# A change to a kernel

A Trainium2 kernel in raw Bass. Each change is traced through the code before it is run; then its result is given, and at the end why.

## The inputs

From the reference program:

~~~python
kernel_name = 'mk_vit_tower_postln_d2_tok_img768_r4_b79022'
~~~

The reference program's inputs, by name, type and shape:

~~~text
x: float32 [32, 3, 96, 96]
L0_tok_W: float32 [768, 192]
L0_tok_b: float32 [192]
L0_tok_positions: float32 [1, 192, 14, 14]
L0_tok_cls_embedding: float32 [1, 1, 192]
L0_attn_qkv_w: float32 [576, 192]
L0_attn_qkv_b: float32 [576]
L0_attn_ln_g: float32 [192]
L0_attn_ln_b: float32 [192]
L0_ffn_ln1_w: float32 [192]
L0_ffn_ln2_w: float32 [192]
L0_ffn_c_attn_w: float32 [576, 192]
L0_ffn_c_proj_w: float32 [192, 192]
L0_ffn_w_g: float32 [8, 192]
L0_ffn_c_fc: float32 [8, 192, 768]
L0_ffn_c_proj_e: float32 [8, 768, 192]
L1_attn_scale: float32 [12]
L1_attn_w_qkv: float32 [576, 192]
L1_attn_w_proj: float32 [192, 192]
L1_attn_b_proj: float32 [192]
L1_ffn_attn_q: float32 [4, 192, 768]
L1_ffn_attn_k: float32 [4, 192, 768]
L1_ffn_attn_v: float32 [4, 192, 768]
L1_ffn_attn_o: float32 [4, 768, 192]
L1_ffn_ffn_wi: float32 [4, 192, 768]
L1_ffn_ffn_wo: float32 [4, 768, 192]
L1_ffn_ln1: float32 [4, 192]
L1_ffn_ln2: float32 [4, 192]
L1_ffn_ln_f: float32 [192]
L1_ffn_rel_emb: float32 [32, 12]
L1_ffn_gate_w: float32 [2, 192, 8]
L1_ffn_moe_w1: float32 [2, 8, 192, 768]
L1_ffn_moe_w2: float32 [2, 8, 768, 192]
~~~

## The kernel

This version passes the check below. Parts that the changes do not touch are left out, as marked.

~~~python
from contextlib import ExitStack
import numpy as np
import concourse.bass as bass
from concourse import mybir
ALU = mybir.AluOpType
# ... lines 6 to 11 stand in the diff
B, CIN, IMGSZ, PATCH = 32, 3, 96, 16
GRID = IMGSZ // PATCH
NTOK = GRID * GRID + 1
C = 192
KC = C // 2
H = 12
IPG = 3
TG = IPG * NTOK
G = -(-B // IPG)
T = G * TG
T_REAL = B * NTOK
PD = CIN * PATCH * PATCH
PCH = PD // 128
F = 768
FC = F // 128
E = 8
TOP_K = 2
CAP = TOP_K * T_REAL // E
CAP += CAP % 2
LAYERS = 4
MOE_LAYERS = (1, 3)
NEG = -1.0e30
# ... lines 34 to 40 stand in the diff
class Att:
    def __init__(self, a):
        self.a = a
        self.t5 = a >= T5
        self.d = T5_D if self.t5 else SMALL_D
        self.rows = 64 if self.t5 else 32
        self.per_chunk = 128 // self.rows
        self.chunks = H // self.per_chunk
        self.items = self.chunks // 3
        self.proj = a != NEIGH
        self.pe_mask = not self.t5
        self.och = 128 if self.t5 else KC
# ... lines 53 to 60 left out
def stages():
    out = [("att", 0), ("att", 1), ("ffn", 0), ("att", 2)]
    for l in range(LAYERS):
        out += [("att", T5 + l), ("ffn", 1 + l)]
    return out
def ffn_runs(f):
    if f == 0:
        return list(range(E))
# ... lines 69 to 74 stand in the diff
        return [[("Q", g, j)] for j in range(s.items)] + [[("K", g, j)] for j in range(s.items)] + \
               [[("V", g, j)] for j in range(s.items)]
    out = []
# ... lines 78 to 86 left out
    for n in range(units + 3):
        g, u = divmod(n, 4)
        if u == 0:
# ... lines 90 to 99 left out
            if a in (NEIGH, DIAG) and g >= 3:
                fill.append([("N2", g - 3)])
            if g + 2 < G:
                fill.append([("A", g + 2)])
            count, given, gap = len(fill), 0, 0
# ... lines 105 to 110 stand in the diff
            steps.append([("PT", (n - 2) // 4, (n - 2) % 4)])
        if 3 <= n:
            steps.append([("PV", (n - 3) // 4, (n - 3) % 4)])
# ... lines 114 to 129 left out
    last = [G - 2, G - 1] if s.proj else []
    if s.proj and ("Y", G - 2) in out:
        last = [G - 1]
# ... lines 133 to 137 left out
def ffn_order(f):
    out = []
    runs = ffn_runs(f)
# ... lines 141 to 180 stand in the diff
                turned[key] = len(turned)
            if step[0] in ("TOK", "Y", "N2") or (st == ("att", NEIGH) and step[0] == "PV" and step[2] == 3) \
                    or (step[0] == "D" and step[1] == len(ffn_runs(st[1])) - 1):
# ... lines 184 to 198 stand in the diff
GAIN = {("att", 1): 0, ("ffn", 0): 1}
for _l in range(LAYERS):
    GAIN[("att", T5 + _l)] = 2 + 2 * _l
    GAIN[("ffn", 1 + _l)] = 3 + 2 * _l
NGAIN = 2 + 2 * LAYERS
WG = {0: 0, 2: 1, 4: 2}
QK_SMALL = 4 * 32 * 3
AWB_W = 4 * 2 * QK_SMALL + 2 * C
# ... lines 207 to 213 stand in the diff
            return ctx.enter_context(nc.sbuf_tensor(name, shape, dt))
        def ps(name, shape):
            return ctx.enter_context(nc.psum_tensor(name, shape, F32))
        def sem(name):
# ... lines 218 to 249 stand in the diff
        mv = sb("mv", [TG, NORM_RING, 2])
        var = sb("var", [TG, NORM_RING])
        rs = sb("rs", [TG, NORM_RING])
# ... lines 253 to 262 left out
        hot1 = sb("hot1", [TG, G, E])
        hot2 = sb("hot2", [TG, G, E])
        both = sb("both", [TG, G, E])
        cnt = sb("cnt", [TG, 2, G, E])
        cw = sb("cw", [TG, G, E])
        onesr = sb("onesr", [1, 2])
        ps_turn = ps("ps_turn", [128, 512])
        ps_proj = ps("ps_proj", [128, 2, 512])
        ps_score = ps("ps_score", [128, 2, 512])
        ps_pt = ps("ps_pt", [128, 512])
        ps_o = ps("ps_o", [128, 2, 512])
# ... lines 274 to 280 stand in the diff
        norm_done = sem("norm_done")
        pool_step = sem("pool_step")
        turn_full = sem("turn_full")
        xt_ready = sem("xt_ready")
        proj_full = sem("proj_full")
        proj_taken = [sem(f"proj_taken{i}") for i in range(2)]
        score_full = sem("score_full")
        score_taken = [sem(f"score_taken{i}") for i in range(2)]
        shifted = sem("shifted")
        prob_ready = sem("prob_ready")
        pt_full = sem("pt_full")
        pt_taken = sem("pt_taken")
        o_full = sem("o_full")
        o_ready = sem("o_ready")
        gap_ready = sem("gap_ready")
        egap_ready = sem("egap_ready")
        hot_ready = sem("hot_ready")
        gate_ready = sem("gate_ready")
        out_done = sem("out_done")
        dve_step = sem("dve_step")
        ident = const[:, K_IDENT:K_IDENT + TG]
        band = const[:, K_BAND:K_BAND + TG]
# ... lines 303 to 323 stand in the diff
                sp.dma_start(dst, src).then_inc(const_in, 16)
            def load_patch(g):
                if g >= PATCH_RING:
# ... lines 327 to 366 stand in the diff
            def proj_bank(key):
                n = PROJ[key]
                if n >= 2:
                    pe.wait_ge(proj_taken[n % 2], n // 2)
                return ps_proj[:, n % 2, :]
            def proj_out(key):
                n = PROJ[key]
                pe.wait_ge(proj_taken[n % 2], n // 2 + 1)
# ... lines 375 to 379 left out
            def turn(st, g):
                n = TURNED[(st, "A", g)]
                pe.wait_ge(norm_done, READY[(st, g)] + 1)
# ... lines 383 to 388 stand in the diff
                    for c in range(2):
                        last = pe.matmul(ps_turn[0:KC, (2 + c) * TG:(3 + c) * TG], src[:, g, c * KC:(c + 1) * KC],
                                         band, start=True, stop=True)
                last.then_inc(turn_full, 1)
            def att_step(st, step):
# ... lines 394 to 396 left out
                par = g % 2
# ... lines 398 to 400 left out
                elif kind == "TOK":
                    bank = proj_bank(key)
                    pe.wait_ge(patch_in[g % PATCH_RING], 16 * (g // PATCH_RING + 1))
# ... lines 404 to 406 left out
                    last.then_inc(proj_full, 1)
                elif kind in ("Q", "K"):
                    j = step[2]
                    bank = proj_bank(key)
                    pe.wait_ge(xt_ready, TURNED[(st, "A", g)] + 1)
# ... lines 412 to 427 stand in the diff
                                             stop=(n == len(terms) - 1))
                    last.then_inc(proj_full, 1)
                elif kind == "V":
                    j = step[2]
# ... lines 432 to 442 stand in the diff
                    u = step[2]
                    bank = score_bank(key)
                    if u == 0:
# ... lines 446 to 455 left out
                    last.then_inc(score_full, 1)
# ... lines 457 to 465 left out
                elif kind == "PV":
# ... lines 467 to 471 left out
                    for i, (c, p) in enumerate(s.heads(u)):
                        h = s.head(c, p)
                        at = (h % 6) * (s.d + 1)
                        last = pe.matmul(ps_o[0:TG, h // 6, at:at + s.d + 1], probt[:, u % 2, i, :], v[:, (a * G + g) % 3, h, :],
                                         start=True, stop=True, skip_group_check=True)
                    if u == 3:
                        last.then_inc(o_full, 1)
                elif kind == "OT":
# ... lines 480 to 483 left out
                    for i in range(n):
                        m = j * n + i
                        last = pe.transpose(bank[0:s.och, i * TG:(i + 1) * TG],
                                            o[:, par, m * s.och:(m + 1) * s.och], ident)
                    last.then_inc(proj_full, 1)
                elif kind == "Y":
                    bank = proj_bank(key)
# ... lines 491 to 499 stand in the diff
                    last.then_inc(proj_full, 1)
            def ffn_step(st, step):
                f = st[1]
                kind = step[0]
                key = (st, *step)
                if kind == "A":
                    turn(st, step[1])
                elif kind == "L":
# ... lines 508 to 516 stand in the diff
                    pe.wait_ge(hot_ready, 1)
                    rhs = both[:].rearrange("p g e -> p (g e)")
                    pe.matmul(bank[0:TG, 0:G * E], before_m, rhs, start=True, stop=True)
                    pe.matmul(bank[0:TG, G * E:2 * G * E], ones_m, rhs, start=True, stop=True).then_inc(score_full, 1)
                elif kind == "U":
                    _, k, b, m = step
                    r = RUN0[f] + k
# ... lines 524 to 560 stand in the diff
                    (att_step if st[0] == "att" else ffn_step)(st, step)
        @block.scalar
        def _(act):
            def take_proj(key):
                n = PROJ[key]
                act.wait_ge(proj_full, n + 1)
                return ps_proj[:, n % 2, :], proj_taken[n % 2]
# ... lines 568 to 579 stand in the diff
                                              ps_turn[0:KC, 2 * TG:4 * TG].rearrange("p (c n) -> p c n", c=2), ACT.Copy)
                last.then_inc(xt_ready, 1)
            act.wait_ge(const_in, 16 * NCONST)
            act.wait_ge(setup_done, 1)
            gates = 0
            for st in stages():
                for step in order(st):
# ... lines 587 to 590 left out
                    elif kind in ("Q", "K"):
                        bank, taken = take_proj(key)
                        j = step[2]
                        dst = qt if kind == "Q" else kt
                        act.activation(dst[:, step[1] % 2, 3 * j:3 * j + 3, :],
                                       bank[:, 0:3 * TG].rearrange("p (c n) -> p c n", c=3), ACT.Copy).then_inc(taken, 1)
                    elif kind == "E":
                        _, g, u = step
                        a = st[1]
                        n = SCORE[(st, "S", g, u)]
                        if ATTS[a].t5:
                            act.wait_ge(shifted, unit(a - T5, g, u) + 1)
                        else:
                            act.wait_ge(score_taken[n % 2], n // 2 + 1)
                        act.activation(prob[:, unit(a, g, u) % 3, :, :], prob[:, unit(a, g, u) % 3, :, :], ACT.Exp).then_inc(prob_ready, 1)
                    elif kind == "PT":
                        _, g, u = step
                        act.wait_ge(pt_full, unit(st[1], g, u) + 1)
                        act.activation(probt[:, u % 2, :, :], ps_pt[0:TG, 0:3 * TG].rearrange("p (c n) -> p c n", c=3),
                                       ACT.Copy).then_inc(pt_taken, 1)
                    elif kind == "OT":
                        bank, taken = take_proj(key)
                        _, g, j = step
                        s = ATTS[st[1]]
                        n = s.ochunks // s.items
                        act.activation(ot[0:s.och, g % 2, j * n:(j + 1) * n, :],
                                       bank[0:s.och, 0:n * TG].rearrange("p (c n) -> p c n", c=n),
                                       ACT.Copy).then_inc(taken, 1)
                    elif kind == "GATE":
                        gates += 1
                        act.wait_ge(gap_ready, gates)
                        act.activation(egap[:], gap[:], ACT.Exp).then_inc(egap_ready, 1)
# ... lines 623 to 632 stand in the diff
            def link(ins):
                steps[0] += 1
                ins.then_inc(pool_step, 1)
                pool.wait_ge(pool_step, steps[0])
            pool.wait_ge(const_in, 16 * NCONST)
            pool.wait_ge(setup_done, 1)
            for (st, kind, g), n in NORMS.items():
                m = n % NORM_RING
                v, r, t = var[:, m:m + 1], rs[:, m:m + 1], tmp[:, 0:1]
                pool.wait_ge(stats_ready, n + 1)
                for _ in range(3):
                    link(pool.tensor_tensor(t, r, r, ALU.mult))
# ... lines 645 to 651 stand in the diff
                    return pool.tensor_scalar(dst, src, r, None, ALU.mult)
                if kind == "TOK":
                    link(centred(xng, xg))
                    link(pool.tensor_tensor(xng, xng, row[:, R_LNG, :], ALU.mult))
# ... lines 656 to 668 left out
                elif st == ("att", CAUSAL):
                    last = centred(xng, xg)
                elif st == ("ffn", LAYERS):
                    link(scaled(xng, xg))
                    link(pool.tensor_tensor(xng, xng, row[:, R_LNF, :], ALU.mult))
# ... lines 674 to 679 stand in the diff
            steps = [0]
            def link(ins):
                steps[0] += 1
                ins.then_inc(dve_step, 1)
                dve.wait_ge(dve_step, steps[0])
            def tell(ins, which, value):
                ins.then_inc(which, 1)
                dve.wait_ge(which, value)
# ... lines 688 to 706 left out
            def take_proj(key):
                n = PROJ[key]
                dve.wait_ge(proj_full, n + 1)
                return ps_proj[:, n % 2, :], proj_taken[n % 2], n // 2 + 1
            def take_score(key):
                n = SCORE[key]
                dve.wait_ge(score_full, n + 1)
                return ps_score[:, n % 2, :], score_taken[n % 2], n // 2 + 1
            def softmax_shift(st, step, t5_units):
                a, (_, g, u) = st[1], step
                bank, taken, value = take_score((st, *step))
                scores = bank[0:TG, 0:3 * TG].rearrange("p (h k) -> p h k", h=3)
                dst = prob[:, unit(a, g, u) % 3, :, :]
# ... lines 720 to 723 left out
                ins = dve.tensor_tensor(dst, scores, negmax[:].unsqueeze(2).to_broadcast([TG, 3, TG]), ALU.add)
# ... lines 725 to 728 left out
            def divide(a, g):
                s = ATTS[a]
                dve.wait_ge(o_full, a * G + g + 1)
# ... lines 732 to 734 left out
                for b in range(2):
                    ins = dve.tensor_tensor(
# ... lines 737 to 742 left out
            dve.wait_ge(const_in, 16 * NCONST)
            link(dve.tensor_copy(identb[:], ident))
            for a, at in enumerate((K_BLOCK, K_CAUSAL, K_DIAG)):
                for i in range(3):
# ... lines 747 to 770 stand in the diff
                if st[0] == "att" and st[1] < T5:
                    scale_weights(st[1])
                for step in order(st):
                    kind = step[0]
                    key = (st, *step)
                    if kind == "TOK":
                        g = step[1]
                        bank, taken, value = take_proj(key)
# ... lines 779 to 789 stand in the diff
                        softmax_shift(st, step, 0)
                    elif kind == "PV" and step[2] == 3:
# ... lines 792 to 797 left out
                    elif kind == "Y":
                        g, a = step[1], st[1]
                        bank, taken, value = take_proj(key)
# ... lines 801 to 810 left out
                    elif kind == "N2":
                        g = step[1]
                        before = "PV" if st == ("att", NEIGH) else "Y" if st[0] == "att" else "D"
                        dve.wait_ge(norm_done, NORMS[(st, before, g)] + 1)
                        norm_slot((st, "N2", g))
                        rms = st == ("att", DIAG)
                        src = held[:, g, :] if st[0] == "ffn" else x[:, g, :]
                        start_norm((st, "N2", g), src, rms, RMS_EPS if rms else LN_EPS)
                    elif kind == "L":
                        g = step[1]
                        bank, taken, value = take_score(key)
# ... lines 822 to 831 left out
                    elif kind == "CNT":
                        bank, taken, value = take_score(key)
# ... lines 834 to 853 left out
                    elif kind == "D":
# ... lines 855 to 859 left out
                        if e < 0:
                            ins = dve.tensor_tensor(x[:, g, :], bank[0:TG, 0:C], x[:, g, :], ALU.add)
                        else:
                            ins = dve.scalar_tensor_tensor(out=x[:, g, :], in0=bank[0:TG, 0:C],
# ... lines 864 to 873 left out
def lay_out(inp):
# ... lines 875 to 879 left out
    patches = z.reshape(G, TG, PCH, 128).transpose(0, 3, 2, 1)
    def chunks(w, k):
        return w.reshape(-1, k, w.shape[-1]).transpose(1, 0, 2)
    def flat(w):
        return w.reshape(w.shape[0], -1)
    t = np.arange(TG)
    same = (t[:, None] // NTOK) == (t[None, :] // NTOK)
    const = np.zeros((TG, K_WIDTH), np.float32)
# ... lines 888 to 894 left out
    const[:, K_IOTA:] = np.tile(np.arange(E), G)
    edge = np.where((t % NTOK == 0) | (t % NTOK == NTOK - 1), 2.0, 3.0).astype(np.float32)[None]
    rows = np.zeros((TG, 6, C), np.float32)
# ... lines 898 to 904 left out
    for i in range(IPG):
        rows[i * NTOK, R_POS] = f["L0_tok_cls_embedding"][0, 0]
        rows[i * NTOK + 1:(i + 1) * NTOK, R_POS] = pos
        rows[i * NTOK + 1:(i + 1) * NTOK, R_TOKB] = f["L0_tok_b"]
    gains = np.zeros((NGAIN, C), np.float32)
# ... lines 910 to 917 stand in the diff
    n = np.abs(rel)
    me = nb // 2
    nf = np.maximum(n, 1).astype(np.float32)
    large = me + (np.log(nf / np.float32(me)) / np.float32(np.log(maxd / me)) * np.float32(nb - me)).astype(np.int32)
    buckets = (rel > 0) * nb + np.where(n < me, n, np.minimum(large, nb - 1))
    heads = [ATTS[T5].head(c, s) for u in range(4) for c, s in ATTS[T5].heads(u)]
    bias = np.zeros((TG, H, TG), np.float32)
# ... lines 925 to 937 left out
    aw_neigh = np.concatenate(
# ... lines 939 to 948 left out
    wo_t5 = np.stack([flat(chunks(f["L1_ffn_attn_o"][l], 128)) for l in range(LAYERS)])
    up, down = list(f["L0_ffn_c_fc"]), list(f["L0_ffn_c_proj_e"])
    for l in range(LAYERS):
        up.append(f["L1_ffn_ffn_wi"][l])
        down.append(f["L1_ffn_ffn_wo"][l])
# ... lines 954 to 969 stand in the diff
    out = nc.dram_tensor("out_dram", (T_REAL, C), F32, kind="ExternalOutput").ap()
    tower(nc, *args, out)
    r = run_bass_kernel_spmd(nc, [arrays], core_ids=[0])
    return r.results[0]["out_dram"].reshape(B, NTOK, C)
~~~

## The check

Each version is built for the chip and then run in the instruction-level simulator with its race detector on. The run must end, and the outputs must be finite and agree with the reference within bounds. A version can fail by a data race, a semaphore race, a deadlock, NaN or inf, wrong values, a read of memory that it has not written, or a refusal by the build. The simulator fills memory that was never written with NaN and refuses most reads of bytes that still belong to an earlier tile. The race detector takes semaphore waits and drains, with what follows from them, as order. Queue order serves between TensorE's matmuls and transposes, except in the row-tile case below; on another engine it does not order a compute instruction's write after an earlier compute instruction's read, whatever the distance. It also counts as data races, when nothing orders them, two engines on one PSUM bank and 32-partition quadrant, reads included; two matmuls from different row tiles of one tiling mode into one bank and quadrant; and two Pool instructions in which different Q7 cores both read or both write the same 16 partitions, the cores being counted from each operand's start partition. A wait on an engine's compute instruction covers its earlier compute instructions. Most reads of SBUF or PSUM bytes last written under another tensor's name are refused, padding included.

## Change 1, to the kernel above

~~~diff
--- before.py
+++ after.py
@@ -6,6 +6,7 @@
 ACT = mybir.ActivationFunctionType
 AX = mybir.AxisListType
 F32 = mybir.dt.float32
+F32R = mybir.dt.float32r
 BF16 = mybir.dt.bfloat16
 I32 = mybir.dt.int32
 U32 = mybir.dt.uint32
@@ -34,7 +35,11 @@
 LN_EPS, RMS_EPS = 1e-5, 1e-6
 SMALL_D = C // H
 T5_D = 64
-BLOCKS = [(0, 4), (4, 4), (8, 3)]
+BLOCKS = [(0, 3), (3, 3), (6, 3), (9, 2)]
+NB = len(BLOCKS)
+BLOCK_OF = [b for b, (g0, n) in enumerate(BLOCKS) for _ in range(n)]
+TP = TG + TG % 2
+CX = 2 * 128
 RSQRT_SEED = 1597463007.0
 NEIGH, CAUSAL, DIAG, T5 = 0, 1, 2, 3
 NATT = 3 + LAYERS
@@ -69,6 +74,11 @@
     return [-1] + (list(range(E)) if f - 1 in MOE_LAYERS else [])
 def is_moe(f):
     return f == 0 or f - 1 in MOE_LAYERS
+RUN0 = {0: 0}
+for _f in range(LAYERS):
+    RUN0[_f + 1] = RUN0[_f] + len(ffn_runs(_f))
+NRUNS = RUN0[LAYERS] + len(ffn_runs(LAYERS))
+FFN_AFTER = {CAUSAL: 0} | {T5 + l: 1 + l for l in range(LAYERS)}
 def att_order(a):
     s = ATTS[a]
     def qkv(g):
@@ -105,6 +115,8 @@
         steps = []
         if n < units:
             steps.append([("S", g, u)])
+        if n == 1 and a in FFN_AFTER:
+            out.append(("W", RUN0[FFN_AFTER[a]]))
         if 1 <= n <= units:
             steps.append([("E", (n - 1) // 4, (n - 1) % 4)])
         if 2 <= n < units + 2:
@@ -141,40 +153,47 @@
     before = []
     for k in range(len(runs)):
         for b, (g0, n) in enumerate(BLOCKS):
-            if k == 0 and not (f == 0 and b == 2):
+            if k == 0:
                 for g in range(g0, g0 + n):
                     out.append(("A", g))
                     if f == 0:
                         out.append(("L", g))
             if f == 0 and (k, b) == (0, 1):
                 out += [("U", k, b, m) for m in range(FC)]
-                for g in range(BLOCKS[2][0], G):
+                for g in range(g0 + n, G):
                     out += [("A", g), ("L", g)]
                 out += [("CNT",), ("GATE",)] + before
-                before = [("D", k, g) for g in range(g0, g0 + n)]
-                continue
-            for m in range(FC):
-                out.append(("U", k, b, m))
-                if m and before:
-                    out.append(before.pop(0))
+                before = []
+            else:
+                for m in range(FC):
+                    out.append(("U", k, b, m))
+                    if m and before:
+                        out.append(before.pop(0))
+                    if m == 0 and b == 1 and k + 1 < len(runs):
+                        out.append(("W", RUN0[f] + k + 1))
+            if f == 0 and (k, b) == (0, 1):
+                out.append(("W", RUN0[f] + 1))
             out += before
             before = [("D", k, g) for g in range(g0, g0 + n)]
-            if f and is_moe(f) and (k, b) == (0, 2):
+            if f and is_moe(f) and (k, b) == (0, NB - 1):
                 out += [("L", g) for g in range(G)] + [("GATE",)]
     out += before
     if f == LAYERS:
         out += [("N2", g) for g in range(G)]
-    return out
+    seen = set()
+    return [x for x in out if x not in seen and not seen.add(x)]
 def order(stage):
     return att_order(stage[1]) if stage[0] == "att" else ffn_order(stage[1])
 def numbered():
-    proj, score, turned, ready, norms = {}, {}, {}, {}, {}
+    proj, score, turned, ready, norms, hidden = {}, {}, {}, {}, {}, {}
     every = stages()
     for st, after in zip(every, every[1:] + [None]):
         for step in order(st):
             key = (st, *step)
             if step[0] in ("TOK", "Q", "K", "V", "OT", "Y", "U"):
                 proj[key] = len(proj)
+                if step[0] == "U":
+                    hidden[key] = len(hidden)
             elif step[0] in ("S", "L", "CNT", "D"):
                 score[key] = len(score)
             elif step[0] == "A":
@@ -184,15 +203,11 @@
                 g = step[2] if step[0] == "D" else step[1]
                 norms[(st, step[0], g)] = len(norms)
                 ready[(st if step[0] == "TOK" else after, g)] = len(norms) - 1
-    return proj, score, turned, ready, norms
-PROJ, SCORE, TURNED, READY, NORMS = numbered()
+    return proj, score, turned, ready, norms, hidden
+PROJ, SCORE, TURNED, READY, NORMS, HIDDEN = numbered()
 NORM_RING = 6
-RUN0 = {0: 0}
-for _f in range(LAYERS):
-    RUN0[_f + 1] = RUN0[_f] + len(ffn_runs(_f))
-NRUNS = RUN0[LAYERS] + len(ffn_runs(LAYERS))
 FW_RING = 2
-PATCH_RING = 3
+PATCH_RING = 2
 K_IDENT, K_BAND, K_BLOCK, K_CAUSAL, K_DIAG, K_BEFORE, K_ONES, K_IOTA = [TG * i for i in range(8)]
 K_WIDTH = 7 * TG + G * E
 R_LNG, R_LNB, R_BPROJ, R_LNF, R_POS, R_TOKB = range(6)
@@ -207,7 +222,7 @@
 AWC_W = 2 * 2 * QK_SMALL + 2 * C + 2 * C
 AWE_W = 3 * 2 * F
 WO_W = FC * C
-def tower(nc, patches, tok_w, consts, rows, gains, gates_w, head_scale, bias_src, edge,
+def tower(nc, patches, tok_w, consts, rows, gains, gains_ffn, gates_w, head_scale, bias_src, edge,
           aw_neigh, aw_causal, aw_diag, aw_t5, wo_t5, w1_all, w2_all, out):
     with ExitStack() as ctx:
         def sb(name, shape, dt=F32):
@@ -218,32 +233,48 @@
             return ctx.enter_context(nc.semaphore(name))
         x = sb("x", [TG, G, C])
         held = sb("held", [TG, G, C])
-        xn = sb("xn", [TG, G, C])
-        xt = sb("xt", [KC + 1, 2, T])
+        xn = sb("xn", [TG, G, CX])
+        xt = sb("xt", [KC + 1, 2, 2, TG])
+        xa_hi = sb("xa_hi", [128, G, TP], F32R)
+        xa_lo = sb("xa_lo", [128, G, TP], F32R)
+        xb = sb("xb", [128, G, TP], F32R)
         xband = sb("xband", [KC + 1, 2, 2, TG])
         patch = sb("patch", [128, PATCH_RING, PCH, TG])
         tokw = sb("tokw", [128, PCH, C])
         const = sb("const", [TG, K_WIDTH])
         row = sb("row", [TG, 6, C])
         gain = sb("gain", [KC, 2, NGAIN])
-        gatew = sb("gatew", [KC, 2, 3, E])
+        gainf = sb("gainf", [128, 2, 1 + LAYERS])
+        gatew = sb("gatew", [128, 2, 3, E])
+        gate_hi = sb("gate_hi", [128, 2, 3, E], F32R)
+        gate_lo = sb("gate_lo", [128, 2, 3, E], F32R)
         hscale = sb("hscale", [KC, QK_SMALL])
         identb = sb("identb", [TG, TG], BF16)
         maskb = sb("maskb", [TG, 3, 3, TG], BF16)
         relbias = sb("relbias", [TG, H, TG])
-        aw = sb("aw", [128, 2, AWE_W])
-        wo = sb("wo", [128, 2, WO_W])
-        w1 = sb("w1", [KC, FW_RING, 2 * F])
-        w2 = sb("w2", [128, FW_RING, FC * C])
-        qt = sb("qt", [128, 2, 6, TG])
-        kt = sb("kt", [128, 2, 6, TG])
-        v64 = sb("v64", [TG, 3, H, T5_D + 1])
+        aw_small = sb("aw_small", [KC + 1, AWB_W])
+        aw_big = sb("aw_big", [KC, AWE_W])
+        wo = sb("wo", [128, WO_W])
+        w1_in = sb("w1_in", [128, 2, F])
+        w2_in = sb("w2_in", [128, FC * C])
+        w1_hi = sb("w1_hi", [128, FW_RING, 2, F], F32R)
+        w1_lo = sb("w1_lo", [128, FW_RING, 2, F], F32R)
+        w2_hi = sb("w2_hi", [128, FW_RING, FC, C], F32R)
+        w2_lo = sb("w2_lo", [128, FW_RING, FC, C], F32R)
+        with ExitStack() as att_only:
+            def sa(name, shape):
+                return att_only.enter_context(nc.sbuf_tensor(name, shape, F32))
+            qt = sa("qt", [128, 2, 6, TG])
+            kt = sa("kt", [128, 2, 6, TG])
+            v64 = sa("v64", [TG, 3, H, T5_D + 1])
+            prob = sa("prob", [TG, 3, 3, TG])
+            probt = sa("probt", [TG, 2, 3, TG])
+            o = sa("o", [TG, 2, F])
+            ot = sa("ot", [128, 2, 6, TG])
+        hid_hi = sb("hid_hi", [128, 2, FC, 3 * TP], F32R)
+        hid_lo = sb("hid_lo", [128, 2, FC, 3 * TP], F32R)
+        hid = sb("hid", [128, 2, 3 * TP])
         v16 = sb("v16", [TG, 3, H, SMALL_D + 1])
-        prob = sb("prob", [TG, 3, 3, TG])
-        probt = sb("probt", [TG, 2, 3, TG])
-        o = sb("o", [TG, 2, F])
-        ot = sb("ot", [128, 2, 6, TG])
-        hid = sb("hid", [128, 2, FC, 4 * TG])
         negmax = sb("negmax", [TG, 3])
         rden = sb("rden", [TG, H])
         stat = sb("stat", [TG, 6])
@@ -274,7 +305,11 @@
         const_in = sem("const_in")
         patch_in = [sem(f"patch_in{i}") for i in range(PATCH_RING)]
         aw_in = [sem(f"aw_in{i}") for i in range(2)]
-        fw_in = [sem(f"fw_in{i}") for i in range(FW_RING)]
+        fw_in = sem("fw_in")
+        fw_hi = sem("fw_hi")
+        fw_ready = sem("fw_ready")
+        xhi_ready = sem("xhi_ready")
+        hid_ready = sem("hid_ready")
         setup_done = sem("setup_done")
         aw_scaled = sem("aw_scaled")
         stats_ready = sem("stats_ready")
@@ -303,21 +338,23 @@
         before_m = const[:, K_BEFORE:K_BEFORE + TG]
         ones_m = const[:, K_ONES:K_ONES + TG]
         iota = const[:, K_IOTA:K_IOTA + G * E].rearrange("p (g e) -> p g e", g=G)
-        def aw_part(slot, at, n):
-            return aw[:, slot, at:at + 2 * n].rearrange("p (c n) -> p c n", c=2)
+        def aw_part(a, at, n):
+            w = aw_small if a in (NEIGH, DIAG) else aw_big
+            return w[:, at:at + 2 * n].rearrange("p (c n) -> p c n", c=2)
+        aw_uses = {NEIGH: 16, DIAG: 32, CAUSAL: 16} | {T5 + l: 16 + 32 * (l + 1) for l in range(LAYERS)}
         def tokens(g, n=1):
             return slice(g * TG, (g + n) * TG)
         def v_of(a):
             return v64 if ATTS[a].t5 else v16
         def unit(a, g, u):
             return (a * G + g) * 4 + u
-        NCONST = 10
+        NCONST = 11
         def last_item(table, st):
             return max(n for key, n in table.items() if key[0] == st)
         block = ctx.enter_context(nc.Block())
         @block.sync
         def _(sp):
-            for dst, src in ((const[:], consts), (tokw[:], tok_w), (row[:], rows), (gain[:], gains),
+            for dst, src in ((const[:], consts), (tokw[:], tok_w), (row[:], rows), (gain[:], gains), (gainf[:], gains_ffn),
                              (gatew[:], gates_w), (hscale[:], head_scale), (relbias[:], bias_src),
                              (xband[KC:KC + 1, 0, 0, :], edge), (xband[KC:KC + 1, 1, 0, :], edge),
                              (onesr[:], consts[0:1, K_ONES:K_ONES + 2])):
@@ -327,40 +364,41 @@
                     sp.wait_ge(proj_full, PROJ[(("att", 0), "TOK", g - PATCH_RING)] + 1)
                 sp.dma_start(patch[:, g % PATCH_RING, :, :], patches[g]).then_inc(patch_in[g % PATCH_RING], 16)
             def load_aw(a):
-                if a >= 2:
-                    st = ("att", a - 2)
-                    sp.wait_ge(proj_full, last_item(PROJ, st) + 1)
+                before = {DIAG: NEIGH, T5: CAUSAL}.get(a, a - 1)
+                if a > CAUSAL:
+                    sp.wait_ge(proj_full, last_item(PROJ, ("att", before)) + 1)
+                    if a == DIAG:
+                        sp.wait_ge(o_full, (NEIGH + 1) * G)
                 src = (aw_neigh, aw_causal, aw_diag)[a] if a < T5 else aw_t5[a - T5]
-                sp.dma_start(aw[0:src.shape[0], a % 2, 0:src.shape[1]], src).then_inc(aw_in[a % 2], 16)
+                dst = aw_small if a in (NEIGH, DIAG) else aw_big
+                sp.dma_start(dst[0:src.shape[0], 0:src.shape[1]], src).then_inc(aw_in[a % 2 if a < T5 else 1], 16)
                 if a >= T5:
-                    sp.dma_start(wo[:, a % 2, :], wo_t5[a - T5]).then_inc(aw_in[a % 2], 16)
+                    sp.dma_start(wo[:], wo_t5[a - T5]).then_inc(aw_in[1], 16)
             def load_fw(r):
-                s = r % FW_RING
-                if r >= FW_RING:
-                    f = max(f for f in RUN0 if RUN0[f] <= r - FW_RING)
-                    k = r - FW_RING - RUN0[f]
-                    sp.wait_ge(score_full, SCORE[(("ffn", f), "D", k, G - 1)] + 1)
-                sp.dma_start(w1[:, s, :], w1_all[r]).then_inc(fw_in[s], 16)
-                sp.dma_start(w2[:, s, :], w2_all[r]).then_inc(fw_in[s], 16)
-            for g in range(PATCH_RING):
-                load_patch(g)
+                if r >= 1:
+                    sp.wait_ge(fw_ready, r)
+                sp.dma_start(w1_in[:].rearrange("p c n -> p (c n)"), w1_all[r]).then_inc(fw_in, 16)
+                sp.dma_start(w2_in[:], w2_all[r]).then_inc(fw_in, 16)
+            load_patch(0)
+            load_patch(1)
             load_aw(0)
             for g in range(PATCH_RING, G):
                 load_patch(g)
             load_aw(1)
-            for r in range(FW_RING):
-                load_fw(r)
+            load_fw(0)
             for st in stages():
-                if st[0] == "att" and st[1] + 2 < NATT:
-                    load_aw(st[1] + 2)
-                if st[0] == "ffn":
-                    for k in range(len(ffn_runs(st[1]))):
-                        if RUN0[st[1]] + k + FW_RING < NRUNS:
-                            load_fw(RUN0[st[1]] + k + FW_RING)
+                for step in order(st):
+                    if step[0] == "W" and step[1] + 1 < NRUNS:
+                        load_fw(step[1] + 1)
+                if st[0] == "att":
+                    a = st[1]
+                    after = {NEIGH: DIAG, CAUSAL: T5, DIAG: None}.get(a, a + 1)
+                    if after is not None and after < NATT:
+                        load_aw(after)
             for g in range(G):
                 n = min(TG, T_REAL - g * TG)
                 sp.wait_ge(norm_done, READY[(None, g)] + 1)
-                sp.dma_start(out[g * TG:g * TG + n, :], xn[0:n, g, :]).then_inc(out_done, 16)
+                sp.dma_start(out[g * TG:g * TG + n, :], xn[0:n, g, 0:C]).then_inc(out_done, 16)
             sp.wait_ge(out_done, 16 * G)
         @block.tensor
         def _(pe):
@@ -383,6 +421,11 @@
                 if n:
                     pe.wait_ge(xt_ready, n)
                 src = x if st == ("att", DIAG) else xn
+                if st[0] == "ffn":
+                    for c in range(2):
+                        last = pe.transpose(ps_turn[:, c * TP:c * TP + TG], src[:, g, c * 128:(c + 1) * 128], ident)
+                    last.then_inc(turn_full, 1)
+                    return
                 for c in range(2):
                     last = pe.transpose(ps_turn[0:KC, c * TG:(c + 1) * TG], src[:, g, c * KC:(c + 1) * KC], ident)
                 if st == ("att", NEIGH):
@@ -412,16 +455,16 @@
                     width = F if s.t5 else QK_SMALL
                     which = 0 if kind == "Q" else 1
                     if a == NEIGH:
-                        parts = [(aw_part(a % 2, (2 * which + i) * 2 * width, width), i) for i in range(2)]
+                        parts = [(aw_part(a, (2 * which + i) * 2 * width, width), i) for i in range(2)]
                     else:
-                        parts = [(aw_part(a % 2, which * 2 * width, width), 0)]
+                        parts = [(aw_part(a, which * 2 * width, width), 0)]
                     for i in range(3):
                         m = 3 * j + i
                         terms = []
                         for w, banded in parts:
                             for c in range(2):
                                 k = KC + 1 if a == NEIGH and c == 0 else KC
-                                src = xband[0:k, par, c, :] if banded else xt[0:k, c, tokens(g)]
+                                src = xband[0:k, par, c, :] if banded else xt[0:k, par, c, :]
                                 terms.append((w[0:k, c, m * 128:(m + 1) * 128], src))
                         for n, (w, src) in enumerate(terms):
                             last = pe.matmul(bank[:, i * TG:(i + 1) * TG], w, src, start=(n == 0),
@@ -432,11 +475,11 @@
                     bank = proj_bank(key)
                     width = F if s.t5 else C
                     at = (4 if s.t5 or a != NEIGH else 8) * (F if s.t5 else QK_SMALL)
-                    w = aw_part(a % 2, at, width)
+                    w = aw_part(a, at, width)
                     n = width // s.items
                     for c in range(2):
                         k = KC + 1 if a == NEIGH and c == 0 else KC
-                        last = pe.matmul(bank[0:TG, 0:n], xt[0:k, c, tokens(g)], w[0:k, c, j * n:(j + 1) * n],
+                        last = pe.matmul(bank[0:TG, 0:n], xt[0:k, par, c, :], w[0:k, c, j * n:(j + 1) * n],
                                          start=(c == 0), stop=(c == 1))
                     last.then_inc(proj_full, 1)
                 elif kind == "S":
@@ -491,9 +534,9 @@
                     for j in range(s.items):
                         proj_out((st, "OT", g, j))
                     if s.t5:
-                        w = wo[:, a % 2, :].rearrange("p (c n) -> p c n", c=FC)
+                        w = wo[:].rearrange("p (c n) -> p c n", c=FC)
                     else:
-                        w = aw_part(a % 2, 4 * QK_SMALL + 2 * C, C)
+                        w = aw_part(a, 4 * QK_SMALL + 2 * C, C)
                     for c in range(s.ochunks):
                         last = pe.matmul(bank[0:TG, 0:C], ot[0:s.och, par, c, :], w[0:s.och, c, :],
                                          start=(c == 0), stop=(c == s.ochunks - 1))
@@ -508,9 +551,11 @@
                     g = step[1]
                     bank = score_bank(key)
                     pe.wait_ge(xt_ready, TURNED[(st, "A", g)] + 1)
-                    for c in range(2):
-                        last = pe.matmul(bank[0:TG, 0:E], xt[0:KC, c, tokens(g)], gatew[:, c, WG[f], :],
-                                         start=(c == 0), stop=(c == 1))
+                    terms = [(xa_hi, gate_hi, 0), (xa_hi, gate_lo, 0), (xa_lo, gate_hi, 0), (xb, gate_hi, 1),
+                             (xb, gate_lo, 1)]
+                    for i, (src, w, c) in enumerate(terms):
+                        last = pe.matmul(bank[0:TG, 0:E], src[:, g, 0:TG], w[:, c, WG[f], :], start=(i == 0),
+                                         stop=(i == len(terms) - 1))
                     last.then_inc(score_full, 1)
                 elif kind == "CNT":
                     bank = score_bank(key)
@@ -524,37 +569,36 @@
                     slot = r % FW_RING
                     bank = proj_bank(key)
                     if m == 0 and b == 0:
-                        pe.wait_ge(fw_in[slot], 32 * (r // FW_RING + 1))
+                        pe.wait_ge(fw_ready, r + 1)
                     g0, n = BLOCKS[b]
                     if m == 0 and k == 0:
                         pe.wait_ge(xt_ready, TURNED[(st, "A", g0 + n - 1)] + 1)
-                    w = w1[:, slot, :].rearrange("p (c n) -> p c n", c=2)
-                    for c in range(2):
-                        last = pe.matmul(bank[:, 0:n * TG], w[:, c, m * 128:(m + 1) * 128], xt[0:KC, c, tokens(g0, n)],
-                                         start=(c == 0), stop=(c == 1))
+                    terms = [(w1_hi, 0, xa_hi), (w1_hi, 0, xa_lo), (w1_lo, 0, xa_hi), (w1_hi, 1, xb), (w1_lo, 1, xb)]
+                    for i, (w, c, src) in enumerate(terms):
+                        last = pe.matmul(bank[:, 0:n * TP], w[:, slot, c, m * 128:(m + 1) * 128],
+                                         src[:, g0:g0 + n, :].rearrange("p g t -> p (g t)"), start=(i == 0),
+                                         stop=(i == len(terms) - 1))
                     last.then_inc(proj_full, 1)
                 elif kind == "D":
                     _, k, g = step
                     r = RUN0[f] + k
                     slot = r % FW_RING
                     bank = score_bank(key)
-                    b = min(g // 4, 2)
+                    b = BLOCK_OF[g]
                     if g == BLOCKS[b][0]:
-                        for m in range(FC - 2, FC):
-                            proj_out((st, "U", k, b, m))
-                    at = (g - BLOCKS[b][0]) * TG
-                    w = w2[:, slot, :].rearrange("p (c n) -> p c n", c=FC)
+                        pe.wait_ge(hid_ready, HIDDEN[(st, "U", k, b, FC - 1)] + 1)
+                    at = (g - BLOCKS[b][0]) * TP
                     for m in range(FC):
-                        last = pe.matmul(bank[0:TG, 0:C], hid[:, (3 * r + b) % 2, m, at:at + TG], w[:, m, :],
-                                         start=(m == 0), stop=(m == FC - 1))
+                        for i, (src, w) in enumerate(((hid_hi, w2_hi), (hid_hi, w2_lo), (hid_lo, w2_hi))):
+                            last = pe.matmul(bank[0:TG, 0:C], src[:, b % 2, m, at:at + TG], w[:, slot, m, :],
+                                             start=(m == 0 and i == 0), stop=(m == FC - 1 and i == 2))
                     last.then_inc(score_full, 1)
             pe.wait_ge(const_in, 16 * NCONST)
             pe.wait_ge(setup_done, 1)
             for st in stages():
                 if st[0] == "att":
                     a = st[1]
-                    uses = sum(32 if b >= T5 else 16 for b in range(a % 2, a + 1, 2))
-                    pe.wait_ge(aw_in[a % 2], uses)
+                    pe.wait_ge(aw_in[a % 2 if a < T5 else 1], aw_uses[a])
                     if a < T5:
                         pe.wait_ge(aw_scaled, a + 1)
                 for step in order(st):
@@ -568,12 +612,18 @@
             def turned(st, g):
                 n = TURNED[(st, "A", g)]
                 act.wait_ge(turn_full, n + 1)
+                if st[0] == "ffn":
+                    f = st[1]
+                    act.activation(xa_hi[:, g, 0:TG], ps_turn[:, 0:TG], ACT.Copy, scale=gainf[:, 0, f:f + 1])
+                    act.activation(xb[:, g, 0:TG], ps_turn[:, TP:TP + TG], ACT.Copy,
+                                   scale=gainf[:, 1, f:f + 1]).then_inc(xhi_ready, 1)
+                    return
                 if st in GAIN:
                     for c in range(2):
-                        last = act.activation(xt[0:KC, c, tokens(g)], ps_turn[0:KC, c * TG:(c + 1) * TG], ACT.Copy,
+                        last = act.activation(xt[0:KC, g % 2, c, :], ps_turn[0:KC, c * TG:(c + 1) * TG], ACT.Copy,
                                               scale=gain[:, c, GAIN[st]:GAIN[st] + 1])
                 else:
-                    last = act.activation(xt[0:KC, :, tokens(g)],
+                    last = act.activation(xt[0:KC, g % 2, :, :],
                                           ps_turn[0:KC, 0:2 * TG].rearrange("p (c n) -> p c n", c=2), ACT.Copy)
                     if st == ("att", NEIGH):
                         last = act.activation(xband[0:KC, g % 2, :, :],
@@ -623,10 +673,19 @@
                     elif kind == "U":
                         bank, taken = take_proj(key)
                         _, k, b, m = step
-                        r = RUN0[st[1]] + k
-                        n = BLOCKS[b][1] * TG
+                        n = BLOCKS[b][1] * TP
+                        h = HIDDEN[key]
                         func = ACT.Relu if ffn_runs(st[1])[k] < 0 else ACT.Gelu
-                        act.activation(hid[:, (3 * r + b) % 2, m, 0:n], bank[:, 0:n], func).then_inc(taken, 1)
+                        if h >= 2:
+                            act.wait_ge(hid_ready, h - 1)
+                        act.activation(hid[:, h % 2, 0:n], bank[:, 0:n], func)
+                        act.activation(hid_hi[:, b % 2, m, 0:n], bank[:, 0:n], func).then_inc(taken, 1)
+                    elif kind == "W":
+                        r = step[1]
+                        act.wait_ge(fw_in, 32 * (r + 1))
+                        act.activation(w1_hi[:, r % FW_RING, :, :], w1_in[:], ACT.Copy)
+                        act.activation(w2_hi[:, r % FW_RING, :, :].rearrange("p m c -> p (m c)"), w2_in[:],
+                                       ACT.Copy).then_inc(fw_hi, 1)
         @block.gpsimd
         def _(pool):
             steps = [0]
@@ -645,7 +704,7 @@
                     link(pool.tensor_tensor(t, t, v, ALU.mult))
                     link(pool.tensor_scalar(t, t, -0.5, 1.5, ALU.mult, ALU.add))
                     link(pool.tensor_tensor(r, r, t, ALU.mult))
-                mean, xg, xng = mv[:, m, 0:1], x[:, g, :], xn[:, g, :]
+                mean, xg, xng = mv[:, m, 0:1], x[:, g, :], xn[:, g, 0:C]
                 def centred(dst, src):
                     return pool.tensor_scalar(dst, src, mean, r, ALU.subtract, ALU.mult)
                 def scaled(dst, src):
@@ -674,6 +733,9 @@
                     last = pool.tensor_tensor(held[:, g, :], held[:, g, :], xng, ALU.add)
                 else:
                     last = scaled(xng, xg)
+                if kind == "Y" and st != ("att", DIAG):
+                    link(last)
+                    last = pool.tensor_copy(xn[:, g, C:CX], xn[:, g, 128:C])
                 last.then_inc(norm_done, 1)
         @block.vector
         def _(dve):
@@ -747,24 +809,31 @@
                     link(dve.tensor_copy(maskb[:, a, i, :], const[:, at:at + TG]))
             link(dve.tensor_tensor(relbias[:], relbias[:],
                                    const[:, K_BLOCK:K_BLOCK + TG].unsqueeze(1).to_broadcast([TG, H, TG]), ALU.add))
-            link(dve.memset(v64[:], 1.0))
             link(dve.memset(v16[:], 1.0))
-            link(dve.memset(xt[KC:KC + 1, 0, :], 1.0))
+            link(dve.memset(xt[KC:KC + 1, :, 0, :], 1.0))
+            for t in (xa_hi, xa_lo, xb):
+                link(dve.memset(t[:, :, TG:TP].bitcast(F32), 0.0))
+            link(dve.memset(w1_lo[64:128, :, 1, :].bitcast(F32), 0.0))
+            link(dve.memset(gate_lo[64:128, 1, :, :].bitcast(F32), 0.0))
+            link(dve.tensor_copy(gate_hi[:], gatew[:]))
+            link(dve.tensor_tensor(gate_lo[:, 0, :, :], gatew[:, 0, :, :], gate_hi[:, 0, :, :].bitcast(F32),
+                                   ALU.subtract))
+            link(dve.tensor_tensor(gate_lo[0:64, 1, :, :], gatew[0:64, 1, :, :], gate_hi[0:64, 1, :, :].bitcast(F32),
+                                   ALU.subtract))
             link(dve.tensor_tensor(row[:, R_POS, :], row[:, R_POS, :], row[:, R_TOKB, :], ALU.add))
             tell(dve.memset(rden[:], 0.0), setup_done, 1)
             def scale_weights(a):
-                dve.wait_ge(aw_in[a % 2], 16 * (a // 2 + 1))
+                dve.wait_ge(aw_in[a % 2], aw_uses[a])
                 n = 2 * QK_SMALL
-                k = KC + 1 if a == NEIGH else KC
                 if a == NEIGH:
                     s = float(SMALL_D) ** -0.5
-                    link(dve.tensor_scalar(aw[0:k, 0, 0:n], aw[0:k, 0, 0:n], 1.2 * s, None, ALU.mult))
-                    ins = dve.tensor_scalar(aw[0:k, 0, n:2 * n], aw[0:k, 0, n:2 * n], -0.2 * s, None, ALU.mult)
+                    link(dve.tensor_scalar(aw_small[:, 0:n], aw_small[:, 0:n], 1.2 * s, None, ALU.mult))
+                    ins = dve.tensor_scalar(aw_small[:, n:2 * n], aw_small[:, n:2 * n], -0.2 * s, None, ALU.mult)
                 elif a == CAUSAL:
-                    ins = dve.tensor_scalar(aw[0:k, 1, 0:n], aw[0:k, 1, 0:n], float(SMALL_D) ** -0.5, None, ALU.mult)
+                    ins = dve.tensor_scalar(aw_big[:, 0:n], aw_big[:, 0:n], float(SMALL_D) ** -0.5, None, ALU.mult)
                 else:
-                    w = aw_part(0, 0, QK_SMALL)[0:k]
-                    ins = dve.tensor_tensor(w, w, hscale[:].unsqueeze(1).to_broadcast([k, 2, QK_SMALL]), ALU.mult)
+                    w = aw_part(DIAG, 0, QK_SMALL)[0:KC]
+                    ins = dve.tensor_tensor(w, w, hscale[:].unsqueeze(1).to_broadcast([KC, 2, QK_SMALL]), ALU.mult)
                 tell(ins, aw_scaled, a + 1)
             gates = 0
             for st in stages():
@@ -779,11 +848,40 @@
                         tell(dve.tensor_tensor(x[:, g, :], bank[0:TG, 0:C], row[:, R_POS, :], ALU.add), taken, value)
                         norm_slot((st, "TOK", g))
                         start_norm((st, "TOK", g), x[:, g, :], False, LN_EPS)
+                    elif kind == "A" and st[0] == "ffn":
+                        g, f = step[1], st[1]
+                        n = TURNED[key]
+                        dve.wait_ge(xhi_ready, sum(1 for k, v in TURNED.items() if k[0][0] == "ffn" and v <= n))
+                        link(dve.scalar_tensor_tensor(
+                            out=xa_lo[:, g, 0:TG], in0=ps_turn[:, 0:TG], scalar=gainf[:, 0, f:f + 1],
+                            in1=xa_hi[:, g, 0:TG].bitcast(F32), op0=ALU.mult, op1=ALU.subtract))
+                        tell(dve.scalar_tensor_tensor(
+                            out=xb[64:128, g, 0:TG], in0=ps_turn[64:128, TP:TP + TG], scalar=gainf[64:128, 1, f:f + 1],
+                            in1=xb[64:128, g, 0:TG].bitcast(F32), op0=ALU.mult, op1=ALU.subtract), xt_ready, n + 1)
+                    elif kind == "W":
+                        r = step[1]
+                        dve.wait_ge(fw_hi, r + 1)
+                        slot = r % FW_RING
+                        link(dve.tensor_tensor(w1_lo[:, slot, 0, :], w1_in[:, 0, :],
+                                               w1_hi[:, slot, 0, :].bitcast(F32), ALU.subtract))
+                        link(dve.tensor_tensor(w1_lo[0:64, slot, 1, :], w1_in[0:64, 1, :],
+                                               w1_hi[0:64, slot, 1, :].bitcast(F32), ALU.subtract))
+                        tell(dve.tensor_tensor(w2_lo[:, slot, :, :].rearrange("p m c -> p (m c)"), w2_in[:],
+                                               w2_hi[:, slot, :, :].rearrange("p m c -> p (m c)").bitcast(F32),
+                                               ALU.subtract), fw_ready, r + 1)
+                    elif kind == "U":
+                        _, k, b, m = step
+                        n, h = BLOCKS[b][1] * TP, HIDDEN[key]
+                        dve.wait_ge(proj_taken[PROJ[key] % 2], PROJ[key] // 2 + 1)
+                        tell(dve.tensor_tensor(hid_lo[:, b % 2, m, 0:n], hid[:, h % 2, 0:n],
+                                               hid_hi[:, b % 2, m, 0:n].bitcast(F32), ALU.subtract), hid_ready, h + 1)
                     elif kind == "V":
                         _, g, j = step
                         bank, taken, value = take_proj(key)
                         s = ATTS[st[1]]
                         hs = H // s.items
+                        if s.t5:
+                            link(dve.memset(v64[:, (st[1] * G + g) % 3, j * hs:(j + 1) * hs, s.d:s.d + 1], 1.0))
                         tell(dve.tensor_copy(v_of(st[1])[:, (st[1] * G + g) % 3, j * hs:(j + 1) * hs, 0:s.d],
                                              bank[0:TG, 0:hs * s.d].rearrange("p (h d) -> p h d", h=hs)), taken, value)
                     elif kind == "S":
@@ -910,8 +1008,11 @@
     gains[0], gains[1] = f["L0_ffn_ln1_w"], f["L0_ffn_ln2_w"]
     gains[2::2], gains[3::2] = f["L1_ffn_ln1"], f["L1_ffn_ln2"]
     gains = gains.reshape(NGAIN, 2, KC).transpose(2, 1, 0)
-    gw = np.stack([f["L0_ffn_w_g"].T, f["L1_ffn_gate_w"][0], f["L1_ffn_gate_w"][1]])
-    gw = gw.reshape(3, 2, KC, E).transpose(2, 1, 0, 3)
+    def twice(w):
+        return np.stack([w[:128], np.concatenate([w[128:], w[128:]])], 1)
+    gains_ffn = twice(np.stack([f["L0_ffn_ln2_w"]] + list(f["L1_ffn_ln2"]), 1))
+    gw = np.stack([f["L0_ffn_w_g"].T, f["L1_ffn_gate_w"][0], f["L1_ffn_gate_w"][1]], 1)
+    gw = twice(gw.reshape(C, 3 * E)).reshape(128, 2, 3, E)
     hs = np.broadcast_to(np.repeat(f["L1_attn_scale"], 32)[None], (KC, QK_SMALL))
     rel = np.arange(NTOK)[None, :] - np.arange(NTOK)[:, None]
     nb, maxd = f["L1_ffn_rel_emb"].shape[0] // 2, 128
@@ -954,16 +1055,16 @@
         if l in MOE_LAYERS:
             up += list(f["L1_ffn_moe_w1"][MOE_LAYERS.index(l)])
             down += list(f["L1_ffn_moe_w2"][MOE_LAYERS.index(l)])
-    w1 = np.stack([flat(chunks(w, KC)) for w in up])
+    w1 = np.stack([flat(twice(w)) for w in up])
     w2 = np.stack([flat(chunks(w, 128)) for w in down])
-    out = [patches, chunks(f["L0_tok_W"], 128), const, rows, gains, gw, hs, bias, edge,
+    out = [patches, chunks(f["L0_tok_W"], 128), const, rows, gains, gains_ffn, gw, hs, bias, edge,
            aw_neigh, aw_causal, aw_diag, aw_t5, wo_t5, w1, w2]
     return [np.ascontiguousarray(a, dtype=np.float32) for a in out]
 def kernel(**inputs):
     import concourse.bacc as bacc
     from concourse.bass_utils import run_bass_kernel_spmd
     nc = bacc.Bacc("TRN2", target_bir_lowering=False, num_devices=1)
-    names = ["patches", "tok_w", "consts", "rows", "gains", "gates_w", "head_scale", "bias_src", "edge", "aw_neigh",
+    names = ["patches", "tok_w", "consts", "rows", "gains", "gains_ffn", "gates_w", "head_scale", "bias_src", "edge", "aw_neigh",
              "aw_causal", "aw_diag", "aw_t5", "wo_t5", "w1_all", "w2_all"]
     arrays = {n + "_dram": a for n, a in zip(names, lay_out(inputs))}
     args = [nc.dram_tensor(n, a.shape, F32, kind="ExternalInput").ap() for n, a in arrays.items()]
~~~

### Trace

**Step 1. Inventory.**
- F32R is added. BLOCKS becomes four blocks, TP = 112, CX = 256.
- RUN0 moves up, and W steps (weight splitting) enter `att_order` and `ffn_order`. Repeated steps are dropped, and HIDDEN numbers the U steps.
- PATCH_RING is 2.
- SBUF: xn widens, xt becomes a two-slot ring, and xa_hi, xa_lo, xb, gainf, gate_hi/lo, aw_small, aw_big, a single wo, w1_in, w2_in and w1/w2 hi/lo appear. qt, kt, v64, prob, probt, o and ot sit in a nested `att_only` stack that closes before hid_hi, hid_lo, hid and v16.
- Semaphores: one fw_in, plus fw_hi, fw_ready, xhi_ready and hid_ready.
- SP: load_aw, load_fw and load_patch are reordered.
- PE: ffn turn uses 128-row chunks; L, U and D use split terms.
- ACT: turned, U, W. Pool: copy into xn columns 192:256. DVE: setup memsets, A, W, U, and a v64 memset in V.
- Host: gains_ffn and duplicated halves of the gates and w1.

**Step 2. Sizes.** NTOK = 37, TG = 111, TP = 112, G = 11. A U output is 3 x 112 = 336 fp32 columns, inside one 512-column bank. The ffn turn ends at column 112 + 111 = 223, also inside one bank. Both fit.

**Step 3. Split arithmetic.** Chunk 0 has terms hi·hi, hi·lo and lo·hi. Chunk 1 has real rows 128:192 duplicated on partitions 64:128. Is the low part of x formed there? DVE writes `xb[64:128, g, 0:TG]` as product minus the old high part. Terms `(w1_hi, 1, xb)` and `(w1_lo, 1, xb)` give hi·hi + lo·hi + hi·lo, because `w1_lo[64:128, :, 1, :]` is set to zero at setup. `gate_lo[64:128, 1]` is zeroed the same way. The arithmetic closes.

**Step 4. The turn handshake.** ACT writes xa_hi and xb, then increments xhi_ready. DVE waits for the count of ffn turns with number <= n, then increments xt_ready to n+1. PE waits `xt_ready >= n` before the next turn. The two readers of ps_turn are therefore serial, and PE follows both.

**Step 5. Weight rings.** load_fw(0) has no wait. load_fw(r) waits `fw_ready >= r`, which DVE raises after its last read of w1_in and w2_in for r-1. ACT waits `fw_in >= 32(r+1)`, and both loads of r must land before the next pair is issued. With r = 0 the values are 32, fw_hi 1, fw_ready 1; with r = 1 they are 64, 2, 2. ACT's writes are covered by the same fw_ready through SP's load. Closed.

**Step 6. Hidden ring.** ACT at h waits `hid_ready >= h-1`, so the DVE read of h-2 is finished before `hid[:, h % 2]` is rewritten. For h = 2 this is 1. D waits for the last U of its block. hid_hi slots go b = 0,1,2,3 as 0,1,0,1, then b = 0 of the next run uses slot 0. D of block b-2 precedes U of block b in PE order, and proj_full carries that to ACT. Sound.

**Step 7. Where do the tensors after `att_only` land?** The nested `with` closes its tensors, so their bytes are free when hid_hi is allocated. Bytes per partition of the closed group:
- qt 2·6·111·4 = 5328, kt 5328
- v64 3·12·65·4 = 9360
- prob 3996, probt 2664
- o 6144, ot 5328
- total 38148

Following group: hid_hi 2·6·336·4 = 16128, hid_lo 16128, hid 2688, total 34944. That is 3204 bytes less than the group it replaces. Relative to qt's start, v16 then occupies 34944 to 37392, and ot occupies 32820 to 38148.

Is reuse certain? Tensors declared before qt sum as x and held 16896, xn 11264, xt 1776, xa/xb 14784, xband 1776, patch 5328, tokw 4608, const 3460, row 4608, small gains and gates 696 (gate_hi/lo add 1152), hscale 1536, identb and maskb 2220, relbias 5328, aw 32256, wo 4608, w1_in and w2_in 10752, and split weights 43008: about 166000. Adding 38148 and 34944 without reuse gives about 239000, above roughly 208 KiB (212992) usable in the Trainium skill's SBUF page. The layout only builds with reuse, and with reuse it fits. The intended overlay is attention against hid, but v16 is itself used by attention.

**Step 8. Does a live v16 meet a live ot?** NEIGH has `proj` false, so it projects nothing through ot. CAUSAL has `proj` true. ACT's OT writes `ot[0:96, g % 2, ...]`; for g odd the start is 32820 + 2664 = 35484. With two 96-row chunks for C = 192 it runs 888 bytes, to 36372. In v16 that is offset 540 to 1428. Slots are 816 bytes and heads 68, so it covers slot 0 heads 7 to 11 and slot 1 heads 0 to 8. Padding each tensor to 32 bytes moves ot by 76 bytes and leaves the overlap.

**Step 9. Does later code rewrite those bytes?** Setup writes v16 once: `link(dve.memset(v16[:], 1.0))`. V writes only `0:s.d`, the first 16 columns. The ones column 16 is never rewritten for v16; the new memset is guarded by `if s.t5`. PV reads `v[:, (a * G + g) % 3, h, :]`, all 17 columns. After OT of g = 1, later CAUSAL groups using slots 0 and 1 read column 16 of those heads. For g = 4, (11+4) % 3 = 0, and for g = 5 it is 1. Those bytes were last written under the name ot, on any schedule, and the simulator refuses such a read. The value would also be a wrong denominator.

**Step 10. A race at the same bytes?** ACT writes ot for g = 1 while PE may be at PV of g = 2, slot 1. PV's wait on pt_taken orders it only if ACT's PT copy follows the OT copy. The placement of OT among the fill is in left-out lines, so a race is possible but not shown. T5 widens the overlap: ot's tail reaches 38148, past v16 into negmax, rden and the small statistics. That comes later in the run.

**Step 11. Weighing.** The rings, splits and handshakes traced hold. The overlay leaves v16 inside the bytes of ot, and CAUSAL uses both. The refused read of the ones column is certain; an unordered pair there is possible and could be reported first. The forecast is a read of bytes holding another tensor's data, during the causal attention.

Verdict before the run: it reads memory that it has not written, or goes out of bounds (chance of passing: 6 in 100).

### Result

The version read memory that it had not written, or went out of bounds.

~~~text
RuntimeError: Attempt to read data for sbuf tensor v16 (id: 46) accessed memory that's potentially conflicting with
  - ot (line 266, 
~~~

## Trying a fix

Steps 7 to 9 found it: `v16` (id 46) shares bytes with `ot` (line 266, where the message is cut). Step 10 adds `negmax` and the small statistics under `ot`'s tail. Everything persistent needs private bytes; declaring the shared region last covers all, while moving `v16` alone would not.

~~~diff
--- before.py
+++ after.py
@@ -262,17 +262,4 @@
         w2_hi = sb("w2_hi", [128, FW_RING, FC, C], F32R)
         w2_lo = sb("w2_lo", [128, FW_RING, FC, C], F32R)
-        with ExitStack() as att_only:
-            def sa(name, shape):
-                return att_only.enter_context(nc.sbuf_tensor(name, shape, F32))
-            qt = sa("qt", [128, 2, 6, TG])
-            kt = sa("kt", [128, 2, 6, TG])
-            v64 = sa("v64", [TG, 3, H, T5_D + 1])
-            prob = sa("prob", [TG, 3, 3, TG])
-            probt = sa("probt", [TG, 2, 3, TG])
-            o = sa("o", [TG, 2, F])
-            ot = sa("ot", [128, 2, 6, TG])
-        hid_hi = sb("hid_hi", [128, 2, FC, 3 * TP], F32R)
-        hid_lo = sb("hid_lo", [128, 2, FC, 3 * TP], F32R)
-        hid = sb("hid", [128, 2, 3 * TP])
         v16 = sb("v16", [TG, 3, H, SMALL_D + 1])
         negmax = sb("negmax", [TG, 3])
@@ -298,4 +285,17 @@
         cw = sb("cw", [TG, G, E])
         onesr = sb("onesr", [1, 2])
+        with ExitStack() as att_only:
+            def sa(name, shape):
+                return att_only.enter_context(nc.sbuf_tensor(name, shape, F32))
+            qt = sa("qt", [128, 2, 6, TG])
+            kt = sa("kt", [128, 2, 6, TG])
+            v64 = sa("v64", [TG, 3, H, T5_D + 1])
+            prob = sa("prob", [TG, 3, 3, TG])
+            probt = sa("probt", [TG, 2, 3, TG])
+            o = sa("o", [TG, 2, F])
+            ot = sa("ot", [128, 2, 6, TG])
+        hid_hi = sb("hid_hi", [128, 2, FC, 3 * TP], F32R)
+        hid_lo = sb("hid_lo", [128, 2, FC, 3 * TP], F32R)
+        hid = sb("hid", [128, 2, 3 * TP])
         ps_turn = ps("ps_turn", [128, 512])
         ps_proj = ps("ps_proj", [128, 2, 512])
~~~

Only `hid_hi`, `hid_lo` and `hid` now share bytes with the attention group, and stage changes are ordered through PE's `proj_full` and `score_full`. The peak grows by about 3300 bytes. The printed tensors then come to about 208200 of about 212,800 bytes, so about 4,600 remain for the left-out declarations, which likely suffices. A later numerical or ordering fault hidden by the early stop remains the other risk. Passing is more likely than not. Chance of passing: 75 in 100.

The patched version was refused by the build.

~~~text
AssertionError: ran out of SBUF while allocating tensor ot (dt.float32[128, 2, 6, 111]); need 5328B, have 3968B (base=225376, top=229344)
  line 1072, in kernel: tower(nc, *args, out)
  line 296, in tower: ot = sa("ot", [128, 2, 6, TG])
  line 289, in sa: return att_only.enter_context(nc.sbuf_tensor(name, shape, F32))
~~~

### A second try, on top of the first

The first try's cause is not refuted, but its patch fell short: the build stopped before the simulator could test the overlap. Allocating `ot` needs 5328 bytes at base=225376 under top=229344, where 3968 remain, so 1360 are missing. Declaring the group last gives up the 3296 bytes by which the hidden tensors are smaller, and the space estimate was too low. A repair must free 1360 bytes or slightly more for padding. `tokw` holds 6 x 192 fp32 values, 4608 bytes, likely read only by TOK. `wo` has the same size and is first loaded by `load_aw(T5)`, after SP waits on `proj_full` for the last CAUSAL item, behind every TOK matmul. One tensor can therefore serve both, without mixing two names over the same bytes.

~~~diff
--- before.py
+++ after.py
@@ -255,5 +255,5 @@
         aw_small = sb("aw_small", [KC + 1, AWB_W])
         aw_big = sb("aw_big", [KC, AWE_W])
-        wo = sb("wo", [128, WO_W])
+        wo = tokw[:].rearrange("p c n -> p (c n)")
         w1_in = sb("w1_in", [128, 2, F])
         w2_in = sb("w2_in", [128, FC * C])
~~~

The base before `ot` falls by 4608 to 220768, and `ot` then ends at 226096, below 229344; the smaller hidden group fits as well. The new write into `tokw` is ordered after the TOK reads, and the DMA fills all 1152 columns before Y reads them. A left-out late use of `tokw`, or a fault hidden behind the original refusal, is the remaining risk, but passing is likelier. Chance of passing: 79 in 100.

The patched version passed the check.

The run confirms both patches together, so the overlap is cured; the first patch alone was refused by the build, the second was not tried alone, and the patched version was not run on a chip. `wo` gives up its own 4608 bytes, so a load must wait for TOK, as `load_aw(T5)` already does. That `tokw` has no later reader was a guess at left-out lines, which the pass supports. The first try's "which likely suffices" is false: `ot` was 1360 bytes short.

## Why change 1 failed

The rule is the check's own: most reads of SBUF or PSUM bytes last written under another tensor's name are refused, this read of `v16` among them. Before the change, `v16` lived throughout and shared no bytes freed by a closed stack. The first try then failed on space: a shared region takes its larger group, and everything lasting comes on top. A chip would be harmed by the overlap too: the code makes the `ot` write destroy the ones behind the softmax denominator (not run).

The trace in hindsight. Steps 7 to 9 decided it, by the real cause; their offsets recount correctly. Step 7 has a false aside: "gate_hi/lo add 1152"; they are 384 bytes, already inside the 696. Its listed tensors sum to 164904, against "about 166000", and the unshared total to 237996; its conclusion that reuse is needed stands. It left out the tensors declared after the hidden group, and keeping them out of the overlay is what made space run out in the first try. Step 9 picks g = 4 and 5; g = 2 also uses slot 1 and could be met earlier, depending on left-out fill order. Step 5 did not test reuse of `w1_hi` slots by PE. The result settles the refusal, not Step 10's possible race, which rested on left-out lines. The patched version lacks that overlap, and the T5 one into `negmax` and `rden`, since those tensors now precede the block.

To carry over. When tensors are put in a nested stack so that later ones reuse their bytes, add up where every tensor allocated after the close lands. Check that none that lands on the closed group's bytes holds a value still needed while that group is in use or after it, above all one initialised once. When such tensors are moved out, add up the space again with the larger group on top of them.
